# A change to a kernel

A Trainium2 kernel in raw Bass. Each change is traced through the code before it is run; then its result is given, and at the end why.

## The inputs

From the reference program:

~~~python
kernel_name = 'mk_gnn_ffn_d1_gnn_r8_162dd4'
~~~

The reference program's inputs, by name, type and shape:

~~~text
x: float32 [1250, 768]
src: int32 [21250]
dst: int32 [21250]
L0_gnn_W1: float32 [768, 2048]
L0_gnn_att_src1: float32 [4, 512]
L0_gnn_att_dst1: float32 [4, 512]
L0_gnn_b1: float32 [2048]
L0_gnn_W2: float32 [2048, 768]
L0_gnn_att_src2: float32 [1, 768]
L0_gnn_att_dst2: float32 [1, 768]
L0_gnn_b2: float32 [768]
L0_ffn_Wr: float32 [768, 8]
L0_ffn_w1: float32 [8, 768, 384]
L0_ffn_w3: float32 [8, 768, 384]
L0_ffn_w2: float32 [8, 384, 768]
L0_ffn_s1: float32 [768, 384]
L0_ffn_s3: float32 [768, 384]
L0_ffn_s2: float32 [384, 768]
~~~

## The kernel

This version passes the check below. Parts that the changes do not touch are left out, as marked.

~~~python
from contextlib import ExitStack
import numpy as np
import concourse.bass as bass
from concourse import mybir
ALU = mybir.AluOpType
ACT = mybir.ActivationFunctionType
AX = mybir.AxisListType
F32 = mybir.dt.float32
F16 = mybir.dt.float16
BF16 = mybir.dt.bfloat16
I32 = mybir.dt.int32
U32 = mybir.dt.uint32
SX = 64.0
SW = 1024.0
SA = 256.0
NEG = -1.0e30
EPS = 1e-5
SLOPE = 0.2
def build(nc, x, src, dst, W1, as1, ad1, b1, W2, as2, ad2, b2, Wr, w1, w3, w2, s1, s3, s2, out):
    N, D = x.shape
    NE = src.shape[0]
    H, C = as1.shape
    E, _, INNER = w1.shape
    T = 125
    NT = N // T
    KD = D // 128
    CH = C // 128
    NCH = H * CH
    KI = INNER // 128
    CAP = -(-N * 2 * 5 // (E * 4))
# ... lines 31 to 37 stand in the diff
    XGN = 8
    TC = 5
    BLK = [(0, 417), (417, 417), (834, 416)]
    TB = [range(0, 4), range(4, 7), range(7, NT)]
    DB = [(0, 500), (500, 375), (875, 375)]
    NB = len(DB)
    NG = NB * (CH + 1)
    NTMP = 5
    assert NT * T == N and NE % T == 0 and SLOTS % 4 == 0
# ... lines 47 to 71 stand in the diff
        names[0] += 1
        return nc.alloc_sbuf_tensor_at(f"sb{names[0]}", list(shape), dt, offset=BASE + off)
    o_ct, o_p, o_h, o_e = 0, 25024, 75040, 116000
# ... lines 75 to 89 stand in the diff
    TMP = at(o, [T, NTMP, 500], F32); o += 10016
    MSKL = [at(o + 5024 * b, [T, 2, N], BF16) for b in range(2)]
    MSK = MSKL[0]
# ... lines 93 to 98 left out
    AR1 = at(o, [T, 2, C], F32); o += 4096
    o_y = o
# ... lines 101 to 105 left out
    o_a = o
# ... lines 107 to 115 stand in the diff
    W2S.append(at(o_a, [128, 2, D], F16))
    HT = [at(o, [128, 2, NCH, T], F16) for o in (o_t, o_h1, o_h1 + 8000, o_y)]
# ... lines 118 to 128 left out
    WS = [at(58368 + b * 27648, [128, 2, 3 * 2304], F16) for b in range(2)]
# ... lines 130 to 145 left out
    def small(shape, dt):
        nonlocal o
        size = int(np.prod(shape[1:])) * {F32: 4, I32: 4, U32: 4, F16: 2, BF16: 2}[dt]
        t = at(o, shape, dt)
        o += -(-size // 32) * 32
        assert BASE + o <= 229344, o
        return t
    idf = small([128, 128], F32)
    idh = small([128, 128], F16)
    idb = small([128, 128], BF16)
    ones = small([T, 128], F16)
    io392 = at(o_w2s + 30720, [T, SLOTS], F16)
# ... lines 158 to 169 stand in the diff
    SEL = small([12, NB, 2], F32)
    AL = small([T, 2, H + 1, NT], F32)
    ALF = small([T, H + 1, NT], F32)
    MX = small([T, NT], F32)
    ZZ = small([T, NT], F32)
    MM = small([T, NT], F32)
    AA = small([T, 2, NT], F32)
    TR = small([2 * NT, T], F32)
    CS = small([T, NC], F32)
# ... lines 179 to 195 left out
    WK = mid([T, 2, NT], F32)
    CA = mid([T, 3, 2, NT], F32)
# ... lines 198 to 202 left out
    WSL = mid([GP, 4, E], F32)
# ... lines 204 to 207 left out
    tokid = mid([T, NT], F32)
# ... lines 209 to 216 stand in the diff
    MSKD = dram("mask_d", [NT, T, N], BF16)
# ... lines 218 to 223 left out
    with ctx:
        PS = ctx.enter_context(nc.psum_tensor("PS", [128, 8, 512], F32))
# ... lines 226 to 234 left out
        def sem(name):
            return ctx.enter_context(nc.semaphore(name))
        s_const = sem("consts_made")
        s_edges = sem("edges_loaded")
        s_x = [sem(f"x_loaded{b}") for b in range(3)]
        s_bias = sem("biases_loaded")
# ... lines 241 to 247 stand in the diff
        s_xn = sem("x_normalised")
        s_xT = sem("x_transposed")
        s_xth = sem("xT_hi_made")
        s_xtl = sem("xT_lo_made")
        s_xts = [sem(f"xT_slot{b}") for b in range(3)]
# ... lines 253 to 256 left out
        s_proj = sem("projection_done")
        s_hh = sem("h_hi_made")
        s_hl = sem("h_used")
# ... lines 260 to 266 stand in the diff
        s_go = sem("general_onehot_made")
        s_gu = sem("general_onehot_used")
        s_gd = sem("general_chunk_done")
        s_gk = sem("general_chunk_kept")
        s_ctok = sem("counts_final")
        s_mt = sem("mask_transposed")
        s_mm = sem("mask_made")
        s_ms = [sem(f"mask_stored{b}") for b in range(2)]
        s_ml = [sem(f"masks_loaded{b}") for b in range(2)]
        s_vp = sem("v2_product_made")
        s_va = sem("v2_sum_made")
# ... lines 278 to 306 left out
        s_vs = sem("v2_split")
        s_w2g = [sem(f"w2_in_slot{b}") for b in range(3)]
# ... lines 309 to 332 left out
        s_sg = sem("silu_made")
        s_gx = sem("gate_times_up")
        s_ah = sem("act_hi")
        s_alo = sem("act_lo")
# ... lines 337 to 351 left out
        s_ed = sem("expert_down_done")
# ... lines 353 to 360 left out
        def w1_in(h, k):
# ... lines 362 to 364 left out
            return WST[:, u % 2, 0:C], s_wst[u % 2], 16 * (u // 2 + 1 + (1 - u % 2))
        def step(h, b, i):
# ... lines 367 to 372 stand in the diff
            return (0, 2, 6)[j % 3]
# ... lines 374 to 391 stand in the diff
                return range(g - NG + W2_EARLY, g - NG + W2_EARLY + 1)
# ... lines 393 to 402 left out
        def _(sp):
# ... lines 404 to 409 left out
            sp.dma_start(W1F[:, :, :], W1[:, 0:C].rearrange("(k p) c -> p k c", p=128)).then_inc(s_wst[0], 16)
            with nc.allow_non_contiguous_dma(reason="one small column load"):
                sp.dma_start(b1c[:, :], b1.rearrange("(c p) -> p c", p=128)).then_inc(s_bias, 16)
# ... lines 413 to 421 stand in the diff
                for r in ROWS:
                    n = r.stop - r.start
                    sp.dma_start(AR1[r, 0, :], as1[h:h + 1, :].to_broadcast([n, C])).then_inc(s_arep, 16)
                    sp.dma_start(AR1[r, 1, :], ad1[h:h + 1, :].to_broadcast([n, C])).then_inc(s_arep, 16)
            def load_w1_rows(h, ks):
                for k in ks:
                    load_w(w1_use(h, k), W1[128 * k:128 * k + 128, C * h:C * h + C])
            def store_xt(i):
                sp.wait_ge(s_xtl, i + 1)
# ... lines 431 to 442 stand in the diff
            def load_v2(ch):
                if ch >= 3:
# ... lines 445 to 461 stand in the diff
                sp.wait_ge(s_ald, 16 * (h + 1))
# ... lines 463 to 491 left out
            def store_h1(k):
                h, b = divmod(k, NB)
                j0, nj = TB[b].start, len(TB[b])
                sp.wait_ge(s_y6, CH * (k + 1))
                for part in range(2):
# ... lines 497 to 507 stand in the diff
                    sp.dma_start(MSKD[j, r], MSK[r, j % 2, :]).then_inc(s_ms[j % 2], 16)
# ... lines 509 to 522 left out
            for h in range(H):
                if h + 1 < H:
# ... lines 525 to 533 left out
                    if h + 2 < H:
                        load_al(h + 2)
                        load_w1_rows(h + 2, range(2))
                    load_masks(h + 1, 3)
# ... lines 538 to 543 stand in the diff
                            load_masks(h + 2, t)
                    else:
# ... lines 546 to 552 stand in the diff
                    store_h1(NB * h + 1)
# ... lines 554 to 637 left out
        def _(pool):
            made = [0]
            def link(ins):
                made[0] += 1
                ins.then_inc(s_const, 1)
                pool.wait_ge(s_const, made[0])
            for t in (idf, idh, idb):
# ... lines 645 to 681 stand in the diff
                nc.gpsimd.tensor_tensor(X2[:, j, :], X2[:, j, :], B2R[:, :], ALU.add).then_inc(s_xb, 1)
            pool.wait_ge(s_at2, NT)
            link(nc.gpsimd.memset(TRI[:, :], 1.0))
            link(nc.gpsimd.affine_select(out=TRI[:, :], in_=TRI[:, :], compare_op=ALU.is_gt, fill=0.0,
                                         base=0, pattern=[[-1, T]], channel_multiplier=1))
            link(nc.gpsimd.iota(io392[:, :], [[1, SLOTS]], base=0, channel_multiplier=0,
                                allow_small_or_imprecise_dtypes=True))
            if SLOTS > CAP:
                link(nc.gpsimd.memset(io392[:, CAP:SLOTS], -1.0))
            link(nc.gpsimd.iota(tokid[:, :], [[1, NT]], base=0, channel_multiplier=0,
                                allow_small_or_imprecise_dtypes=True))
# ... lines 693 to 749 left out
        def _(act):
            A = nc.scalar.activation
# ... lines 752 to 754 left out
            def w1_hi(h, ks):
                for k in ks:
                    if h and k == 0:
                        act.wait_ge(s_proj, NT * h)
                    w, arrived, value = w1_in(h, k)
                    act.wait_ge(arrived, value)
                    A(W1S[:, k, 0, :], w, ACT.Copy, scale=SW).then_inc(s_wh, 1)
            def h_hi(h, i):
# ... lines 763 to 772 stand in the diff
                if i >= 3:
                    act.wait_ge(s_xts[i % 3], 16 * (i // 3))
                b = 6 - 2 * (i % 2)
                A(XTR[:, i % 3, 0].rearrange("p (a k) n -> p a (k n)", a=2), PS[:, b:b + 2, 0:375],
# ... lines 777 to 796 stand in the diff
                if i == 0 and b == 0:
# ... lines 798 to 801 left out
                A(TMP[:, q % NTMP, 0:n], ROW[:, 1, lo:lo + n], ACT.Identity, bias=ALF[:, h, i:i + 1]).then_inc(s_p1, 1)
# ... lines 803 to 807 left out
            def p_hi(h, b, i):
                q = step(h, b, i)
                lo, n = DB[b]
                act.wait_ge(s_p4, q + 1)
                if h and i < NT - 1:
                    act.wait_ge(s_pf, (NT - 1) * (NB * (h - 1) + b) + i + 1)
# ... lines 814 to 820 stand in the diff
                for u in range(p_made[h], min(p_made[h] + n, NT * NB + 2)):
                    if u == 0:
                        p_branch(h, 0, 0)
                    if u + 1 < NT * NB:
                        p_branch(h, *divmod(u + 1, NT))
                    if u < NT * NB:
                        p_exp(h, *divmod(u, NT))
                    if 1 <= u <= NT * NB:
                        p_hi(h, *divmod(u - 1, NT))
                p_made[h] = min(p_made[h] + n, NT * NB + 2)
# ... lines 831 to 853 left out
            def w2_hi(ch):
# ... lines 855 to 857 left out
                act.wait_ge(s_w2g[u % 3], 16 * (u // 3 + 1))
                A(W2S[ch][:, 0, :], W2G[u % 3][:, :], ACT.Copy, scale=SW).then_inc(s_w2h, 1)
            for j in range(NT):
                act.wait_ge(s_mt, j + 1)
                if j >= 2:
# ... lines 863 to 878 stand in the diff
                    b, c = g // (CH + 1), g % (CH + 1) - 1
                    cur = CUR_STEPS[h][g]
# ... lines 881 to 995 left out
        def _(dve):
            V = nc.vector
            made = [0]
            def link(ins):
                made[0] += 1
                ins.then_inc(s_dve, 1)
                dve.wait_ge(s_dve, made[0])
            dve.wait_ge(s_edges, 32)
            link(V.tensor_copy(EF[:, :, :], ED[:, :, :, :].rearrange("q s a p -> q s (a p)")))
            link(V.tensor_scalar(EQ[:, 0, :], EF[:, 0, :], 1.0 / T, 0.5 / T - 0.5, ALU.mult, ALU.add))
# ... lines 1006 to 1021 stand in the diff
                        V.bn_stats(BSt[:, i, a, :], X[:, i, DH * a:DH * a + DH]).then_inc(s_dve, 1)
                        made[0] += 1
                dve.wait_ge(s_dve, made[0])
# ... lines 1025 to 1039 left out
            def w1_lo(h, ks):
                for k in ks:
# ... lines 1042 to 1059 stand in the diff
                b = 6 - 2 * (i % 2)
                V.tensor_tensor(XTR[:, i % 3, 1].rearrange("p (a k) n -> p a (k n)", a=2), PS[:, b:b + 2, 0:375],
                                XTR[:, i % 3, 0].rearrange("p (a k) n -> p a (k n)", a=2), ALU.subtract
# ... lines 1063 to 1121 stand in the diff
                if h == 0:
                    dve.wait_ge(s_mm, j + 1)
                    mask, junk = MSK[:, j % 2, :], MSKL[1][:, 0, :]
                    if j:
                        dve.wait_ge(s_mu, j)
                else:
# ... lines 1128 to 1134 stand in the diff
                aD = AL[:, 1, h, :]
                link(V.tensor_tensor(ZZ[:, :], MX[:, :], aD, ALU.add))
                link(V.scalar_tensor_tensor(MM[:, :], ZZ[:, :], SLOPE, ZZ[:, :], ALU.mult, ALU.max))
                link(V.tensor_tensor(AA[:, 0, :], aD, MM[:, :], ALU.subtract))
                V.scalar_tensor_tensor(AA[:, 1, :], aD, SLOPE, MM[:, :], ALU.mult, ALU.subtract).then_inc(s_aa, 1)
# ... lines 1140 to 1163 left out
            def p_steps(h, n):
                for u in range(p_made[h], min(p_made[h] + n, NT * NB + 2)):
                    if u < NT * NB:
                        p_leaky(h, *divmod(u, NT))
                    if 1 <= u <= NT * NB:
                        p_count(h, *divmod(u - 1, NT))
                    if 2 <= u:
                        p_lo(h, *divmod(u - 2, NT))
                p_made[h] = min(p_made[h] + n, NT * NB + 2)
# ... lines 1173 to 1199 left out
            def h1_lo(h, b, c):
# ... lines 1201 to 1204 left out
                V.scalar_tensor_tensor(H1O[k % 2][:, 1, 0:nj, c, :], YB[:, y % 3, 0:n].rearrange("p (j n) -> p j n", n=T),
                                       SX, H1O[k % 2][:, 0, 0:nj, c, :], ALU.mult, ALU.subtract).then_inc(s_y6, 1)
            def w2_lo(ch):
                dve.wait_ge(s_w2h, ch + 1)
                V.scalar_tensor_tensor(W2S[ch][:, 1, :], W2G[(NCH + ch) % 3][:, :], SW, W2S[ch][:, 0, :], ALU.mult,
                                       ALU.subtract).then_inc(s_w2l, 1)
            for h in range(H):
# ... lines 1212 to 1218 stand in the diff
                for g in range(NG):
                    b, c = g // (CH + 1), g % (CH + 1) - 1
# ... lines 1221 to 1225 left out
                    if h + 1 < H and g == ROW_AT:
# ... lines 1227 to 1232 stand in the diff
                    if c >= 0:
# ... lines 1234 to 1311 left out
            x2t_lo(NT - 1)
# ... lines 1313 to 1319 stand in the diff
            V.tensor_tensor(LG[:, :, :], LG[:, :, :], RK[:, 0, :].unsqueeze(2).to_broadcast([T, NT, E]),
                            ALU.subtract).then_inc(s_lgm, 1)
            def gate_up(n, w):
                dve.wait_ge(s_sg, n + 1)
# ... lines 1324 to 1442 left out
        def _(pe):
            M = nc.tensor.matmul
            def mm3(out_, lhs, rhs, first, last):
# ... lines 1446 to 1452 stand in the diff
                    ins = nc.tensor.transpose(PS[0:T, 7, ET * a + 85 * q:ET * a + 85 * q + 85],
                                              EK[:, a, T * q:T * q + T], idf[0:85, 0:85])
            ins.then_inc(s_once, 1)
            for i in range(NT):
# ... lines 1457 to 1463 left out
                ins.then_inc(s_xT, 1)
# ... lines 1465 to 1473 stand in the diff
                    for k in range(KD):
                        ins = mm3(PS[0:T, 6 + i % 2, :], lambda a: XTR[:, v % 3, a, k, :],
                                  lambda b: W1S[:, k, b, :], k == 0, k == KD - 1)
                    ins.then_inc(s_proj, 1)
# ... lines 1478 to 1483 left out
            def chain_shift(h):
                pe.wait_ge(s_aa, h + 1)
                nc.tensor.transpose(PS[0:2 * NT, 5, 0:T], AA[:, :, :].rearrange("p a i -> p (a i)"),
# ... lines 1487 to 1522 stand in the diff
                b = 2 * (j % 3)
# ... lines 1524 to 1663 left out
            def rank_rows(r):
# ... lines 1665 to 1670 left out
                for lo in range(0, N, 512):
                    w = min(512, N - lo)
# ... lines 1673 to 1681 stand in the diff
                return ins
            pe.wait_ge(s_wgl, 2)
            for n in range(9):
                m, b = divmod(n, 3)
                lo, w = BLK[b]
# ... lines 1687 to 1732 left out
            for e in range(E):
# ... lines 1734 to 1743 left out
                for c in range(4):
                    g = 4 * e + c
                    if e + 1 < E:
# ... lines 1747 to 1760 stand in the diff
_OUTS = [((1250, 768), 'float32')]
def kernel(**inputs):
# ... lines 1763 to 1768 left out
    for name in _INS:
        a = _np.ascontiguousarray(inputs[name])
        arrays[f"in_{name}_dram"] = a
        args.append(nc.dram_tensor(f"in_{name}_dram", a.shape, _mybir.dt.from_np(a.dtype), kind="ExternalInput").ap())
    for i, (shape, dtype) in enumerate(_OUTS):
        dt = _mybir.dt.from_np(_np.dtype(dtype))
        args.append(nc.dram_tensor(f"out_{i}_dram", shape, dt, kind="ExternalOutput").ap())
# ... lines 1776 to 1778 left out
~~~

## The check

Each version is built for the chip and then run in the instruction-level simulator with its race detector on. The run must end, and the outputs must be finite and agree with the reference within bounds. A version can fail by a data race, a semaphore race, a deadlock, NaN or inf, wrong values, a read of memory that it has not written, or a refusal by the build. The simulator fills memory that was never written with NaN and refuses most reads of bytes that still belong to an earlier tile.

## Change 1, to the kernel above

~~~diff
--- before.py
+++ after.py
@@ -31,7 +31,7 @@
     SLOTS = CAP + CAP % 2
     SC = SLOTS // 4
     DH = D // 2
-    RO, RG, PG = 12, 4, 2
+    RO, RG, PG = 8, 2, 2
     GP = 112
     RANKS = [0, 0, 0, 0, 3, 6, 9, 12, 16, 20]
     TK_AT = 4
@@ -47,25 +47,19 @@
     ET = NE // T
     DC = 50
     NC = N // DC
-    GC = 5
-    GT = ET // (NC // GC)
-    PADT = 4
     MARGIN = 250
     KC = NT * DC
-    window = []
-    for c in range(GC):
-        lo = (c * DC * NE // N - MARGIN) // T
-        hi = -(-((c + 1) * DC * NE // N + MARGIN) // T)
-        window.append((lo + PADT, hi + PADT))
-    assert window[0][0] >= 0 and window[-1][1] <= GT + 2 * PADT
-    KT = ET + 2 * PADT
-    selfs = [sorted({(c * DC) // T, (c * DC + DC - 1) // T}) for c in range(GC)]
-    jobs = [[("e", t) for t in range(*window[c])] + [("s", t) for t in selfs[c]] for c in range(GC)]
-    NJ = sum(len(j) for j in jobs)
-    KA = KT + NT
-    TOTAL = NE + N
+    SP = 512
+    KA = ET + 1
+    assert ET % 2 == 0 and KC <= SP
+    reach = [(max(0, c * DC * NE // N - MARGIN) // T, min(ET, -(-((c + 1) * DC * NE // N + MARGIN) // T)))
+             for c in range(NC)]
+    met = [[c for c in range(NC) if reach[c][0] <= t < reach[c][1]] for t in range(ET)]
+    assert all(1 <= len(m) <= 2 for m in met)
+    TOTAL = NE
     PIECES = [(0, 2), (2, 5), (5, NT)]
     OLP = -(-KA // NT)
+    Q0 = 7
     BASE = 16512
     names = [0]
     def at(off, shape, dt):
@@ -75,15 +69,13 @@
     CT = at(o_ct, [T, NT, N], F16)
     P = at(o_p, [T, NT, 2, N], F16)
     OL = at(o_p, [T, KA, T], F16)
-    XA = at(o_p, [T, NT, D], F32)
-    W1F = at(o_p + 30720, [128, KD, C], F32)
     HB = [at(o_h + b * 20480, [T, NT, 2, C], F16) for b in range(2)]
     ED = at(o_h + 20480, [85, 2, 2, T], I32)
     EF = at(o_h + 20480 + 2048, [85, 2, 2 * T], F32)
     EQ = at(o_h + 20480 + 4096, [85, 2, 2 * T], I32)
     EG = at(o_h + 20480 + 6144, [85, 2, 2 * T], F32)
     EK = at(o_h + 20480 + 8192, [85, 2, 2 * T], F32)
-    OR = at(o_h + 20480, [T, RO, KC], F16)
+    OR = at(o_h + 20480, [T, RO, 2, KC], F16)
     o = o_e
     ROW = at(o, [T, 2, N], F32); o += 10016
     o_t = o
@@ -107,9 +99,15 @@
     ROWM = at(o, [T, N], F32); o += 5024
     assert o <= 207008, o
     A2W = at(o_a - 2016, [12, 500], F32)
-    WV = [at(o_e + 3072 * b, [128, D], F32) for b in range(3)]
-    A2R = at(o_t, [128, 2, D], F32)
-    VP = [at(o_t + 6144 + 3072 * b, [128, D], F32) for b in range(2)]
+    XA = at(o_y, [T, NT, D], F32)
+    assert o_y + 4 * NT * D <= o
+    W1F = at(o_ct, [128, KD, C], F32)
+    BS1 = at(o_ct + 12288, [T, NT, 2, 6], F32)
+    MV1 = at(o_ct + 12800, [T, NT, 2], F32)
+    WV = [at(o_y + 3072 * b, [128, D], F32) for b in range(3)]
+    A2R = at(o_y + 9216, [128, 2, D], F32)
+    VP = [at(o_y + 15360 + 3072 * b, [128, D], F32) for b in range(4)]
+    assert o_y + 15360 + 4 * 3072 <= o
     W2S = [at(o_w2s + 3072 * i, [128, 2, D], F16) for i in range(9)]
     assert o_w2s + 9 * 3072 <= o_y
     W2S += [at(o_h + 3072 * i, [128, 2, D], F16) for i in range(6)]
@@ -158,12 +156,13 @@
     io8 = small([T, E], F32)
     LG = small([T, NT, E], F32)
     o_k = o_h + 20480 + 16000
-    iok = at(o_k, [T, KC], F16)
-    iot = at(o_k + 1024, [T, T], F16)
-    KEY = at(o_k + 1280, [T, KA], F32)
-    SLO = at(o_k + 2048, [T, KA], F32)
-    onesf = at(o_k + 2816, [T, 128], F32)
-    QI = at(o_k + 3328, [T, NT], I32)
+    iok = at(o_k, [T, 2, KC], F16)
+    iot = at(o_k + 2048, [T, T], F16)
+    KEY = at(o_k + 2304, [T, KA], F32)
+    SLO = at(o_k + 3072, [T, KA], F32)
+    onesf = at(o_k + 3840, [T, 128], F32)
+    assert o_k + 3840 + 512 <= o_e
+    big = small([T, 1], F32)
     b1c = small([128, NCH], F32)
     V2F = small([128, NCH, 2], F32)
     V2S = small([128, NCH, 20], F16)
@@ -209,8 +208,6 @@
     rowid = mid([T, NT], F32)
     MV = mid([T, NT, 2], F32)
     assert o <= 207008, o
-    BS1 = at(o_h + 20480 + 14336, [T, NT, 2, 6], F32)
-    MV1 = at(o_h + 20480 + 15360, [T, NT, 2], F32)
     def dram(name, shape, dt):
         return nc.dram_tensor(name, list(shape), dt, kind="Internal").ap()
     XTD = dram("xt_d", [NT, 128, 2 * KD * T], F16)
@@ -241,7 +238,6 @@
         s_once = sem("keys_then_total_on_tensor_engine")
         s_a2v = sem("a2_loaded")
         s_dve = sem("dve_step")
-        s_act = sem("act_step")
         s_keys = sem("keys_made")
         s_var = sem("variance_made")
         s_sd = sem("deviation_made")
@@ -260,7 +256,8 @@
         s_ol = sem("source_onehots_made")
         s_or = sem("pair_onehot_made")
         s_cm = sem("pair_onehot_used")
-        s_k2 = sem("keys_advanced")
+        s_slo = sem("sources_in_tile_made")
+        s_od = sem("source_differences_made")
         s_ce = sem("chunk_kept")
         s_cs = sem("count_sum_steps")
         s_pf = sem("p_tile_free")
@@ -367,6 +364,10 @@
             return NT * (NB * h + b) + i
         def ht_use(j):
             return (HT[0], s_ht[0], 16) if j == 0 else (HT[1 + (j - 1) % 3], s_ht[1 + (j - 1) % 3], 16 * (1 + (j - 1) // 3))
+        def x_tile(h, q):
+            return (Q0 + q) % NT if h == 0 else q
+        def x_use(h, q):
+            return Q0 + NT * h + q
         def max_row(h):
             return ROWM[:, :] if 0 < h < H else ROW[:, 0, :]
         def bank2(j):
@@ -374,18 +375,18 @@
         def mask_use(h, j):
             u = (NT // 2) * (h - 1) + j // 2
             return u % 2, 32 * (u // 2 + 1)
-        PJ_STEPS = [2, 1, 1, 0]
-        CUR_STEPS = [[3, 3, 2, 2, 2, 2, 2, 2, 0, 0, 0, 0, 0, 0, 0],
+        PJ_STEPS = [[0, 0, 0, 0, 2, 2, 2, 2, 2, 2], [1] * NT, [1] * NT]
+        CUR_STEPS = [[3, 3, 2, 2, 2, 2, 2, 2, 2, 0, 0, 0, 0, 0, 0],
                      [2, 2, 2, 2, 2, 2, 2, 0, 0, 0, 0, 0, 0, 0, 0],
                      [2, 2, 2, 2, 2, 2, 2, 0, 0, 0, 0, 0, 0, 0, 0],
                      [3, 3, 3, 3, 2, 2, 2, 0, 0, 0, 0, 0, 0, 0, 0]]
         MAX_STEPS = [0, 0, 2, 2, 2, 2, 2, 0, 0, 0, 0, 0, 0, 0, 0]
-        NEXT_STEPS = [[0, 0, 0, 0, 0, 0, 0, 0, 0, 0, 1, 2, 2, 2, 2],
-                      [0, 0, 0, 0, 0, 0, 0, 0, 0, 0, 1, 2, 2, 2, 2],
-                      [0, 0, 0, 0, 0, 0, 0, 0, 0, 0, 2, 2, 3, 3, 3]]
+        NEXT_STEPS = [[0, 0, 0, 0, 0, 0, 0, 0, 0, 0, 0, 2, 2, 2, 2],
+                      [0, 0, 0, 0, 0, 0, 0, 0, 0, 0, 0, 2, 2, 2, 2],
+                      [0, 0, 0, 0, 0, 0, 0, 0, 0, 0, 0, 3, 3, 3, 3]]
         W2_EARLY = 8
         W1_AT = {3: 0, 4: 1, 5: 2, 6: 3, 7: 4, 8: 5}
-        ROW_AT, SHIFT_AT = 1, 8
+        ROW_AT, SHIFT_AT = 1, 10
         P2_STEPS = [0, 0, 0, 0, 6, 6, 6, 6, 6, 2]
         def w2_at(h, g):
             if h == H - 1 and g >= NG - W2_EARLY:
@@ -413,9 +414,6 @@
             def load_w(u, view):
                 sp.wait_ge(s_wl, KD + max(u - 1, 0))
                 sp.dma_start(WST[:, u % 2, :], view).then_inc(s_wst[u % 2], 16)
-            def load_w1(h):
-                load_al(h)
-                load_w1_rows(h, range(KD))
             def load_al(h):
                 if h:
                     sp.wait_ge(s_hl, NT * h)
@@ -431,12 +429,12 @@
                 sp.dma_start(XTD[i], XTR[:, i % 3].rearrange("p a k n -> p (a k n)")).then_inc(s_xts[i % 3], 16)
             def slot_uses(v):
                 return 16 * (v // 3 + 1)
-            def load_xt(h, i):
-                v = NT + NT * h + i
+            def load_xt(h, q):
+                v = x_use(h, q)
+                i = x_tile(h, q)
                 if v - 3 < NT:
                     sp.wait_ge(s_xts[v % 3], slot_uses(v - 3))
-                else:
-                    sp.wait_ge(s_proj, v - 3 - NT + 1)
+                sp.wait_ge(s_proj, v - 3 - Q0 + 1)
                 if h == 0:
                     sp.wait_ge(s_xts[i % 3], slot_uses(i))
                 sp.dma_start(XTR[:, v % 3].rearrange("p a k n -> p (a k n)"), XTD[i]).then_inc(s_xts[v % 3], 16)
@@ -445,17 +443,19 @@
                     sp.wait_ge(s_vp, 2 * (ch - 2))
                 sp.dma_start(WV[ch % 3][:, :], W2[128 * ch:128 * ch + 128, :]).then_inc(s_w2g[ch % 3], 16)
             load_al(0)
+            for i in range(NT):
+                store_xt(i)
+            sp.wait_ge(s_xT, NT)
             sp.dma_start(A2R[:, 0, :], as2.to_broadcast([128, D])).then_inc(s_a2v, 16)
             sp.dma_start(A2R[:, 1, :], ad2.to_broadcast([128, D])).then_inc(s_a2v, 16)
-            for i in range(NT):
-                store_xt(i)
             for ch in range(3):
                 load_v2(ch)
-            for i in range(NT):
-                load_xt(0, i)
-                load_v2(3 + i)
-            for ch in range(3 + NT, NCH):
+            for q in range(3, NT):
+                load_xt(0, q)
+            load_w1_rows(1, range(2))
+            for ch in range(3, 8):
                 load_v2(ch)
+            load_al(1)
             def chain_row(h):
                 sp.wait_ge(s_alc, h + 1)
                 sp.dma_start(ALD[h], TR[0:NT, :]).then_inc(s_ald, 16)
@@ -497,11 +497,12 @@
                     sp.dma_start(H1D[j0:j0 + nj, :, part, CH * h:CH * h + CH, :].rearrange("j p c n -> p j (c n)"),
                                  H1O[k % 2][:, part, 0:nj, :, :].rearrange("p j c n -> p j (c n)")
                                  ).then_inc(s_h1s[k % 2], 16)
-            load_w1(1)
-            sp.wait_ge(s_vp, 2 * NCH)
             chain_row(0)
+            load_w1_rows(1, range(2, KD))
             for i in range(3):
                 load_xt(1, i)
+            for ch in range(8, NCH):
+                load_v2(ch)
             for j in range(NT):
                 sp.wait_ge(s_mm, j + 1)
                 for r in ROWS:
@@ -538,6 +539,7 @@
                     load_masks(h + 1, 4)
                     if h + 2 < H:
                         load_w1_rows(h + 2, range(2, KD))
+                    store_h1(NB * h)
                     chain_shift(h + 1)
                     if h + 2 < H:
                         for t in range(2):
@@ -546,7 +548,6 @@
                         sp.dma_start(WRG[:, :, :], Wr.rearrange("(k p) e -> p k e", p=128)).then_inc(s_wrl, 16)
                         for ch in range(3):
                             load_w2(ch)
-                    store_h1(NB * h)
                     if h + 2 < H:
                         for i in range(3):
                             load_xt(h + 2, i)
@@ -645,37 +646,42 @@
                 link(nc.gpsimd.memset(t[:, :], 0.0))
                 link(nc.gpsimd.affine_select(out=t[:, :], in_=t[:, :], compare_op=ALU.not_equal, fill=1.0,
                                              base=0, pattern=[[-1, 128]], channel_multiplier=1))
-            link(nc.gpsimd.iota(iok[:, :], [[1, KC]], base=0, channel_multiplier=0,
+            link(nc.gpsimd.iota(iok[:, :, :], [[SP, 2], [1, KC]], base=0, channel_multiplier=0,
                                 allow_small_or_imprecise_dtypes=True))
             link(nc.gpsimd.iota(iot[:, :], [[1, T]], base=0, channel_multiplier=0,
                                 allow_small_or_imprecise_dtypes=True))
             link(nc.gpsimd.memset(ones[:, :], 1.0))
             link(nc.gpsimd.memset(onesf[:, :], 1.0))
-            link(nc.gpsimd.memset(KEY[:, 0:KT], -1.0))
-            link(nc.gpsimd.memset(SLO[:, 0:KT], -1.0))
-            link(nc.gpsimd.iota(SLO[:, KT:KA], [[0, NT]], base=0, channel_multiplier=1,
-                                allow_small_or_imprecise_dtypes=True))
-            link(nc.gpsimd.iota(MX[:, :], [[T, NT]], base=0, channel_multiplier=1,
-                                allow_small_or_imprecise_dtypes=True))
-            link(nc.gpsimd.iota(ZZ[:, :], [[T + DC, NT]], base=0, channel_multiplier=1,
-                                allow_small_or_imprecise_dtypes=True))
+            link(nc.gpsimd.memset(KEY[:, ET:KA], -1.0))
+            link(nc.gpsimd.memset(SLO[:, ET:KA], -1.0))
+            link(nc.gpsimd.memset(big[:, :], -NEG))
             link(nc.gpsimd.memset(SEL[:, :, :], 0.0))
             for part in range(2):
                 link(nc.gpsimd.affine_select(out=SEL[:, :, :], in_=SEL[:, :, :], compare_op=ALU.not_equal, fill=1.0,
                                              base=-2 * part, pattern=[[-4, NB], [-1, 2]], channel_multiplier=1))
+            pool.wait_ge(s_slo, 1)
+            for i in range(NT):
+                a, b = OLP * i, min(OLP * (i + 1), KA)
+                nc.gpsimd.tensor_tensor(OL[:, a:b, :], iot[:, :].unsqueeze(1).to_broadcast([T, b - a, T]),
+                                        SLO[:, a:b].unsqueeze(2).to_broadcast([T, b - a, T]), ALU.subtract
+                                        ).then_inc(s_od, 1)
+            def v2_products(chs):
+                for ch in chs:
+                    pool.wait_ge(s_w2g[ch % 3], 16 * (ch // 3 + 1))
+                    for a in range(2):
+                        k = 2 * ch + a
+                        if k >= 4:
+                            pool.wait_ge(s_va, k - 3)
+                        nc.gpsimd.tensor_tensor(VP[k % 4][:, :], WV[ch % 3][:, :], A2R[:, a, :], ALU.mult
+                                                ).then_inc(s_vp, 1)
             pool.wait_ge(s_a2v, 32)
-            for ch in range(NCH):
-                pool.wait_ge(s_w2g[ch % 3], 16 * (ch // 3 + 1))
-                for a in range(2):
-                    k = 2 * ch + a
-                    if k >= 2:
-                        pool.wait_ge(s_va, k - 1)
-                    nc.gpsimd.tensor_tensor(VP[a][:, :], WV[ch % 3][:, :], A2R[:, a, :], ALU.mult).then_inc(s_vp, 1)
+            v2_products(range(5))
             for k in range(KD):
                 w = w1_in(1, k)[0]
                 pool.wait_ge(s_wh, KD + k + 1)
                 link(nc.gpsimd.tensor_scalar(w, w, SW, None, ALU.mult))
                 nc.gpsimd.tensor_tensor(W1S[:, k, 1, :], w, W1S[:, k, 0, :], ALU.subtract).then_inc(s_wl, 1)
+            v2_products(range(5, NCH))
             pool.wait_ge(s_bias, 48)
             for j in range(NT):
                 pool.wait_ge(s_xr[j], 32)
@@ -763,10 +769,11 @@
                 act.wait_ge(s_proj, NT * h + i + 1)
                 if h >= 2 and i == 0:
                     act.wait_ge(s_att, NG * (h - 1))
-                A(HB[h % 2][:, i, 0, :], PS[0:T, 6 + i % 2, :], ACT.Copy, scale=1.0 / SW).then_inc(s_hh, 1)
+                A(HB[h % 2][:, x_tile(h, i), 0, :], PS[0:T, 6 + i % 2, :], ACT.Copy, scale=1.0 / SW
+                  ).then_inc(s_hh, 1)
             def v2_sum(k):
                 act.wait_ge(s_vp, k + 1)
-                A(VP[k % 2][:, :], VP[k % 2][:, :], ACT.Copy, scale=SW, accum_out=V2F[:, k // 2, k % 2:k % 2 + 1]
+                A(VP[k % 4][:, :], VP[k % 4][:, :], ACT.Copy, scale=SW, accum_out=V2F[:, k // 2, k % 2:k % 2 + 1]
                   ).then_inc(s_va, 1)
             for i in range(NT):
                 act.wait_ge(s_xT, i + 1)
@@ -777,20 +784,20 @@
                   ACT.Copy).then_inc(s_xth, 1)
                 if 4 <= i < 4 + KD:
                     w1_hi(0, (i - 4,))
-            k = 0
+            summed = 0
             for i in range(NT):
                 h_hi(0, i)
-                while k * NT < 2 * NCH * (i + 1):
-                    v2_sum(k)
-                    k += 1
-            act.sem_inc(s_ce, 1)
+                if i >= 4:
+                    v2_sum(summed)
+                    summed += 1
             w1_hi(1, range(KD))
-            with act.Fori(0, NC // GC) as g:
-                for c in range(GC):
-                    act.wait_ge(s_cm, 1 + g * NJ + sum(len(j) for j in jobs[:c + 1]))
-                    A(CT[:, :, bass.ds((GC * g + c) * DC, DC)],
-                      PS[0:T, c, 0:KC].rearrange("p (i n) -> p i n", n=DC), ACT.Copy,
-                      accum_out=CS[:, bass.ds(GC * g + c, 1)]).then_inc(s_ce, 1)
+            for c in range(NC):
+                act.wait_ge(s_cm, reach[c][1])
+                A(CT[:, :, c * DC:c * DC + DC], PS[0:T, c % 4, 0:KC].rearrange("p (i n) -> p i n", n=DC), ACT.Copy,
+                  accum_out=CS[:, c:c + 1]).then_inc(s_ce, 1)
+                if c >= 4 and c % 4 < 3:
+                    v2_sum(summed)
+                    summed += 1
             def p_branch(h, b, i):
                 q = step(h, b, i)
                 lo, n = DB[b]
@@ -814,7 +821,7 @@
                 elif h:
                     act.wait_ge(s_att, NG * (h - 1) + (CH + 1) * (b + 1))
                 if q == 0:
-                    act.wait_ge(s_ctok, 1)
+                    act.wait_ge(s_ctok, 2)
                 A(P[:, i, 0, lo:lo + n], TMP[:, q % NTMP, 0:n], ACT.Copy).then_inc(s_p5, 1)
             p_made = [0] * (H + 1)
             def p_steps(h, n):
@@ -863,16 +870,17 @@
                     act.wait_ge(s_ms[j % 2], 32 * (j // 2))
                     act.wait_ge(s_mu, j - 1)
                 A(MSK[:, j % 2, :].rearrange("p (a i n) -> p a i n", a=2, n=T), blocks16(PH, T, 2 * (j % 3)),
-                  ACT.Relu, bias=1.0, scale=-1.0).then_inc(s_act, 1)
-                act.wait_ge(s_act, j + 1)
-                A(MSK[:, j % 2, :], MSK[:, j % 2, :], ACT.Copy, scale=NEG).then_inc(s_mm, 1)
+                  ACT.Relu, bias=big[:, :], scale=NEG).then_inc(s_mm, 1)
                 if j % 3 == 2:
                     h_hi(1, j // 3)
             for h in range(H):
                 if h + 1 < H:
                     for i in range(NT // 3 if h == 0 else 0, NT):
                         h_hi(h + 1, i)
-                        p_steps(h, PJ_STEPS[h])
+                        if h == 0 and i == NT // 3:
+                            for k in range(summed, 2 * NCH):
+                                v2_sum(k)
+                        p_steps(h, PJ_STEPS[h][i])
                 else:
                     p_steps(h, 2)
                 for g in range(NG):
@@ -1006,16 +1014,13 @@
             link(V.tensor_scalar(EQ[:, 1, :], EF[:, 1, :], 1.0 / DC, 0.5 / DC - 0.5, ALU.mult, ALU.add))
             link(V.tensor_copy(EG[:, :, :], EQ[:, :, :]))
             link(V.scalar_tensor_tensor(EK[:, 1, :], EG[:, 0, :], -float(T), EF[:, 0, :], ALU.mult, ALU.add))
-            link(V.scalar_tensor_tensor(EK[:, 0, :], EG[:, 1, :], 1000.0 - DC, EF[:, 1, :], ALU.mult, ALU.add))
+            link(V.scalar_tensor_tensor(EK[:, 0, :], EG[:, 1, :], float(SP - DC), EF[:, 1, :], ALU.mult, ALU.add))
             V.scalar_tensor_tensor(EK[:, 0, :], EG[:, 0, :], float(DC), EK[:, 0, :], ALU.mult, ALU.add
                                    ).then_inc(s_keys, 1)
-            dve.wait_ge(s_const, 15)
-            link(V.tensor_scalar(QI[:, :], MX[:, :], 1.0 / DC, 0.5 / DC - 0.5, ALU.mult, ALU.add))
-            link(V.tensor_copy(MM[:, :], QI[:, :]))
-            link(V.scalar_tensor_tensor(KEY[:, KT:KA], MM[:, :], 1000.0 - DC, ZZ[:, :], ALU.mult, ALU.add))
+            dve.wait_ge(s_const, 13)
             dve.wait_ge(s_once, 1)
-            link(V.tensor_copy(KEY[:, PADT:PADT + ET], PS[0:T, 7, 0:ET]))
-            link(V.tensor_copy(SLO[:, PADT:PADT + ET], PS[0:T, 7, ET:2 * ET]))
+            V.tensor_copy(SLO[:, 0:ET], PS[0:T, 7, ET:2 * ET]).then_inc(s_slo, 1)
+            link(V.tensor_copy(KEY[:, 0:ET], PS[0:T, 7, 0:ET]))
             def norm(X, BSt, MVt, tiles, turn):
                 for i in tiles:
                     for a in range(2):
@@ -1042,18 +1047,19 @@
                     dve.wait_ge(s_wh, KD * h + k + 1)
                     V.scalar_tensor_tensor(W1S[:, k, 1, :], w1_in(h, k)[0], SW, W1S[:, k, 0, :], ALU.mult,
                                            ALU.subtract).then_inc(s_wl, 1)
-            def h_lo(h, i):
-                q = NT * h + i
-                if i == 0:
+            def h_lo(h, q):
+                i = x_tile(h, q)
+                n = NT * h + q
+                if q == 0:
                     dve.wait_ge(s_arep, 64 * (h + 1))
-                dve.wait_ge(s_hh, q + 1)
+                dve.wait_ge(s_hh, n + 1)
                 for a in range(2):
-                    V.tensor_tensor_reduce(HB[h % 2][:, i, 1, :], PS[0:T, 6 + i % 2, :], AR1[:, a, :],
+                    V.tensor_tensor_reduce(HB[h % 2][:, i, 1, :], PS[0:T, 6 + q % 2, :], AR1[:, a, :],
                                            1.0 / (SX * SW), 0.0, ALU.mult, ALU.add, AL[:, a, h, i:i + 1]
                                            ).then_inc(s_dve, 1)
                     made[0] += 1
                     dve.wait_ge(s_dve, made[0])
-                V.scalar_tensor_tensor(HB[h % 2][:, i, 1, :], PS[0:T, 6 + i % 2, :], 1.0 / SW,
+                V.scalar_tensor_tensor(HB[h % 2][:, i, 1, :], PS[0:T, 6 + q % 2, :], 1.0 / SW,
                                        HB[h % 2][:, i, 0, :], ALU.mult, ALU.subtract).then_inc(s_hl, 1)
             for i in range(NT):
                 dve.wait_ge(s_xth, i + 1)
@@ -1063,59 +1069,52 @@
                                 ).then_inc(s_xtl, 1)
                 if 4 <= i < 4 + KD:
                     w1_lo(0, (i - 4,))
-            dve.wait_ge(s_xT, NT)
-            for i in range(NT):
-                a, b = OLP * i, min(OLP * (i + 1), KA)
-                V.tensor_tensor(OL[:, a:b, :], iot[:, :].unsqueeze(1).to_broadcast([T, b - a, T]),
-                                SLO[:, a:b].unsqueeze(2).to_broadcast([T, b - a, T]), ALU.is_equal
-                                ).then_inc(s_ol, 1)
-                h_lo(0, i)
+            for q in range(NT):
+                h_lo(0, q)
+                a, b = OLP * q, min(OLP * (q + 1), KA)
+                dve.wait_ge(s_od, q + 1)
+                V.tensor_scalar(OL[:, a:b, :], OL[:, a:b, :], 0.0, None, ALU.is_equal).then_inc(s_ol, 1)
             def chain_row(h):
                 dve.wait_ge(s_alt, h + 1)
                 if h:
                     dve.wait_ge(s_aad, 16 * h)
                 V.tensor_copy(TR[0:NT, :], PS[0:NT, 5, 0:T]).then_inc(s_alc, 1)
             chain_row(0)
-            with dve.Fori(0, NC // GC) as g:
-                n = 0
-                for c in range(GC):
-                    for kind, t in jobs[c]:
-                        col = (t + GT * g) if kind == "e" else (KT + t + 2 * g)
-                        if n == 0:
-                            dve.wait_ge(s_cm, g * NJ + 1)
-                        elif n >= RO and n % RG == 0:
-                            dve.wait_ge(s_cm, g * NJ + n - RO + RG + 1)
-                        V.tensor_scalar(OR[:, n % RO, :], iok[:, :], 1000.0 * c, KEY[:, bass.ds(col, 1)],
-                                        ALU.add, ALU.is_equal).then_inc(s_or, 1)
-                        n += 1
-                dve.wait_ge(s_or, (g + 1) * NJ)
-                V.tensor_scalar(KEY[:, :], KEY[:, :], -1000.0 * GC, None, ALU.add).then_inc(s_k2, 1)
-                dve.wait_ge(s_k2, g + 1)
-            dve.wait_ge(s_ce, 1 + NC)
+            for t in range(ET):
+                if t >= RO and t % RG == 0:
+                    dve.wait_ge(s_cm, t - RO + RG)
+                c, w = met[t][0], len(met[t])
+                V.tensor_scalar(OR[:, t % RO, 0:w, :], iok[:, 0:w, :], float(SP * c), KEY[:, t:t + 1], ALU.add,
+                                ALU.is_equal).then_inc(s_or, 1)
+            dve.wait_ge(s_ce, NC)
             V.tensor_reduce(MX[:, 0:1], CS[:, :], AX.X, ALU.add).then_inc(s_cs, 1)
             dve.wait_ge(s_once, 2)
             V.tensor_copy(flag[:, :], PS[:, 7, 0:1]).then_inc(s_cs, 1)
             dve.wait_ge(s_cs, 2)
             total = dve.value_load(flag[0:1, 0:1])
             with dve.If(total != TOTAL):
-                V.tensor_scalar(KEY[:, :], KEY[:, :], 1000.0 * NC, None, ALU.add).then_inc(s_gk, 1)
-                dve.wait_ge(s_gk, 1)
                 with dve.Fori(0, NC) as c:
-                    with dve.Fori(0, KA // 2) as t:
+                    with dve.Fori(0, ET // 2) as t:
                         for u in range(2):
-                            dve.wait_ge(s_gu, 1 + c * KA + 2 * t + u)
-                            V.tensor_scalar(OR[:, u, :], iok[:, :], 0.0, KEY[:, bass.ds(2 * t + u, 1)],
+                            dve.wait_ge(s_gu, 1 + c * ET + 2 * t + u)
+                            V.tensor_scalar(OR[:, u, 0, :], iok[:, 0, :], 0.0, KEY[:, bass.ds(2 * t + u, 1)],
                                             ALU.add, ALU.is_equal).then_inc(s_go, 1)
                     dve.wait_ge(s_gd, c + 1)
                     V.tensor_copy(CT[:, :, bass.ds(c * DC, DC)],
                                   PS[0:T, 5, 0:KC].rearrange("p (i n) -> p i n", n=DC)).then_inc(s_gk, 1)
-                    V.tensor_scalar(KEY[:, :], KEY[:, :], -1000.0, None, ALU.add).then_inc(s_gk, 1)
-                    dve.wait_ge(s_gk, 2 * c + 3)
-            V.tensor_copy(MX[:, 0:1], CS[:, 0:1]).then_inc(s_ctok, 1)
-            dve.wait_ge(s_va, 2 * NCH)
-            link(V.memset(V2S[:, :, :], 0.0))
-            link(V.tensor_copy(V2S[:, :, 8:10], V2F[:, :, :]))
-            V.tensor_tensor(V2S[:, :, 10:12], V2F[:, :, :], V2S[:, :, 8:10], ALU.subtract).then_inc(s_vs, 1)
+                    V.tensor_scalar(KEY[:, :], KEY[:, :], -float(SP), None, ALU.add).then_inc(s_gk, 1)
+                    dve.wait_ge(s_gk, 2 * c + 2)
+            flat = CT[:, :, :].rearrange("p i n -> p (i n)")
+            own = flat[:, 0:(NT - 1) * (N + T)].rearrange("p (i n) -> p i n", n=N + T)[:, :, 0:T]
+            V.tensor_tensor(own, own, idh[0:T, 0:T].unsqueeze(1).to_broadcast([T, NT - 1, T]), ALU.add
+                            ).then_inc(s_ctok, 1)
+            own = flat[:, (NT - 1) * (N + T):NT * N]
+            V.tensor_tensor(own, own, idh[0:T, 0:T], ALU.add).then_inc(s_ctok, 1)
+            def v2_split():
+                dve.wait_ge(s_va, 2 * NCH)
+                link(V.memset(V2S[:, :, :], 0.0))
+                link(V.tensor_copy(V2S[:, :, 8:10], V2F[:, :, :]))
+                V.tensor_tensor(V2S[:, :, 10:12], V2F[:, :, :], V2S[:, :, 8:10], ALU.subtract).then_inc(s_vs, 1)
             def chain_max(h, j):
                 if j == 0:
                     dve.wait_ge(s_row, 32 * (h + 1))
@@ -1128,7 +1127,7 @@
                     slot, value = mask_use(h, j)
                     dve.wait_ge(s_ml[slot], value)
                     mask = junk = MSKL[slot][:, j % 2, :]
-                V.tensor_tensor_reduce(junk, mask, max_row(h), 1.0, 3.0 * NEG, ALU.add, ALU.max,
+                V.tensor_tensor_reduce(junk, max_row(h), mask, 1.0, 3.0 * NEG, ALU.subtract, ALU.max,
                                        MX[:, j:j + 1]).then_inc(s_mu, 1)
             def chain_shift(h):
                 dve.wait_ge(s_mu, NT * (h + 1))
@@ -1212,7 +1211,7 @@
                 if h + 1 < H:
                     for i in range(NT // 3 if h == 0 else 0, NT):
                         h_lo(h + 1, i)
-                        p_steps(h, PJ_STEPS[h])
+                        p_steps(h, PJ_STEPS[h][i])
                 else:
                     p_steps(h, 2)
                 maxed = 0
@@ -1227,6 +1226,8 @@
                         chain_row(h + 1)
                     if h + 1 < H and g == SHIFT_AT:
                         chain_shift_rows(h + 1)
+                    if h == 0 and g == CH:
+                        v2_split()
                     p_steps(h, cur // 2)
                     if h + 1 < H:
                         p_steps(h + 1, NEXT_STEPS[h][g] // 2)
@@ -1313,7 +1314,7 @@
             ffn_lo(0, 1)
             ffn_lo(0, 2)
             dve.wait_ge(s_lg, 1)
-            dve.wait_ge(s_const, 25 + KD)
+            dve.wait_ge(s_const, 23 + KD)
             link(V.tensor_scalar(LG[:, :, :], PS[0:T, 5, 0:NT * E].rearrange("p (j e) -> p j e", e=E),
                                  1.0 / (SX * SW), None, ALU.mult))
             link(V.tensor_reduce(RK[:, 0, :], LG[:, :, :], AX.X, ALU.max))
@@ -1446,7 +1447,7 @@
                 for a, b in ((0, 0), (0, 1), (1, 0)):
                     ins = M(out_, lhs(a), rhs(b), start=first and a + b == 0, stop=last and a == 1)
                 return ins
-            pe.wait_ge(s_const, 15)
+            pe.wait_ge(s_const, 13)
             pe.wait_ge(s_keys, 1)
             for a in range(2):
                 for q in range(2):
@@ -1465,9 +1466,10 @@
             def proj(h, tiles=range(NT)):
                 pe.wait_ge(s_wl, KD * (h + 1))
                 for i in tiles:
-                    v = NT + NT * h + i
-                    pe.wait_ge(s_xts[v % 3], 16 * (v // 3 + 1))
-                    if i == 0 and h == 0:
+                    v = x_use(h, i)
+                    if v >= NT:
+                        pe.wait_ge(s_xts[v % 3], 16 * (v // 3 + 1))
+                    elif i == 0:
                         pe.wait_ge(s_xtl, NT)
                     if NT * h + i >= 2:
                         pe.wait_ge(s_hl, NT * h + i - 1)
@@ -1487,36 +1489,33 @@
                                     idf[0:T, 0:T]).then_inc(s_aat, 1)
             proj(0)
             chain_row(0)
-            pe.wait_ge(s_ol, NT)
-            pe.sem_inc(s_cm, 1)
             pe.sem_inc(s_gu, 1)
-            with pe.Fori(0, NC // GC) as g:
-                n = 0
-                for c in range(GC):
-                    pe.wait_ge(s_ce, 1 + GC * g)
-                    for q, (kind, t) in enumerate(jobs[c]):
-                        col = (t + GT * g) if kind == "e" else (KT + t + 2 * g)
-                        if n % PG == 0:
-                            pe.wait_ge(s_or, g * NJ + min(n + PG, NJ))
-                        ins = M(PS[0:T, c, 0:KC], OL[:, bass.ds(col, 1), :], OR[:, n % RO, :], start=q == 0,
-                                stop=q == len(jobs[c]) - 1)
-                        ins.then_inc(s_cm, 1)
-                        n += 1
+            for t in range(ET):
+                if t % OLP == 0:
+                    pe.wait_ge(s_ol, t // OLP + 1)
+                if t % PG == 0:
+                    pe.wait_ge(s_or, min(t + PG, ET))
+                for w, c in enumerate(met[t]):
+                    if t == reach[c][0] and c >= 4:
+                        pe.wait_ge(s_ce, c - 3)
+                    ins = M(PS[0:T, c % 4, 0:KC], OL[:, t, :], OR[:, t % RO, w, :], start=t == reach[c][0],
+                            stop=t == reach[c][1] - 1)
+                ins.then_inc(s_cm, 1)
             pe.wait_ge(s_cs, 1)
             M(PS[:, 7, 0:1], onesf[:, :], MX[:, 0:1], start=True, stop=True).then_inc(s_once, 1)
             pe.wait_ge(s_cs, 2)
             total = pe.value_load(flag[0:1, 0:1])
             with pe.If(total != TOTAL):
                 with pe.Fori(0, NC) as c:
-                    pe.wait_ge(s_gk, 2 * c + 1)
-                    M(PS[0:T, 5, 0:KC], OL[:, 0, :], iok[:, :], start=True, stop=False)
-                    with pe.Fori(0, KA // 2) as t:
+                    pe.wait_ge(s_gk, 2 * c)
+                    M(PS[0:T, 5, 0:KC], OL[:, ET, :], iok[:, 0, :], start=True, stop=False)
+                    with pe.Fori(0, ET // 2) as t:
                         for u in range(2):
-                            pe.wait_ge(s_go, c * KA + 2 * t + u + 1)
-                            M(PS[0:T, 5, 0:KC], OL[:, bass.ds(2 * t + u, 1), :], OR[:, u, :], start=False,
+                            pe.wait_ge(s_go, c * ET + 2 * t + u + 1)
+                            M(PS[0:T, 5, 0:KC], OL[:, bass.ds(2 * t + u, 1), :], OR[:, u, 0, :], start=False,
                               stop=False).then_inc(s_gu, 1)
-                    M(PS[0:T, 5, 0:KC], OL[:, 0, :], iok[:, :], start=False, stop=True).then_inc(s_gd, 1)
-            pe.wait_ge(s_ctok, 1)
+                    M(PS[0:T, 5, 0:KC], OL[:, ET, :], iok[:, 0, :], start=False, stop=True).then_inc(s_gd, 1)
+            pe.wait_ge(s_ctok, 2)
             for j in range(NT):
                 if j >= 3:
                     pe.wait_ge(s_mm, j - 2)
@@ -1673,9 +1672,14 @@
                     ins = M(PSF[0:T, 512 * t + lo:512 * t + lo + w], O3T[k][:, T * j:T * j + T],
                             S3T[:, lo:lo + w], start=True, stop=True)
                 ins.then_inc(s_rr, 1)
-            def down(lhs, wb, o_):
+            def down(lhs, wb, o_, made=None):
                 for q in range(2):
                     for m in range(KI):
+                        if made is not None and q == 0:
+                            pe.wait_ge(s_sg, made + KI)
+                            pe.wait_ge(s_alo, made + m + 1)
+                        elif made is not None:
+                            pe.wait_ge(s_gx, made + KI)
                         ins = mm3(o_(q), lambda a: lhs(a, m),
                                   lambda r: wb[:, r, 2 * HALF + D * m + DH * q:2 * HALF + D * m + DH * q + DH],
                                   m == 0, m == KI - 1)
@@ -1747,14 +1751,12 @@
                         for r in ((0, 1), (2,), (3,), ())[c]:
                             rows_T(4 * (e + 1) + r)
                     if c == 0:
-                        pe.wait_ge(s_alo, 9 + KI * (e + 1))
-                        pe.wait_ge(s_gx, 9 + KI * (e + 1))
                         pe.wait_ge(s_wgl, 3 * (e + 2))
                     if g >= 2:
                         pe.wait_ge(s_yo, g - 1)
                     b = 6 if c % 2 == 0 else 0
                     down(lambda a, m: AE[e % 2][:, a, m, SC * c:SC * c + SC], wb,
-                         lambda q: PS[0:SC, b + q, 0:DH]).then_inc(s_ed, 1)
+                         lambda q: PS[0:SC, b + q, 0:DH], 9 + KI * e if c == 0 else None).then_inc(s_ed, 1)
 _INS = ['x', 'src', 'dst', 'L0_gnn_W1', 'L0_gnn_att_src1', 'L0_gnn_att_dst1', 'L0_gnn_b1', 'L0_gnn_W2',
         'L0_gnn_att_src2', 'L0_gnn_att_dst2', 'L0_gnn_b2', 'L0_ffn_Wr', 'L0_ffn_w1', 'L0_ffn_w3', 'L0_ffn_w2',
         'L0_ffn_s1', 'L0_ffn_s3', 'L0_ffn_s2']
~~~

### Trace

1. Hunks in order, no judgement.
   - RO/RG become 8/2.
   - The grouped edge and self-loop windows become `reach`/`met` over ET tiles. `SP = 512`, `KA = ET + 1`, `Q0 = 7`.
   - XA moves to `o_y`; W1F, BS1 and MV1 move into CT's space. WV, A2R and four VP move to `o_y`. OR becomes [T,8,2,KC]; the `o_k` block is laid out again and `big` is added.
   - s_act and s_k2 go; s_slo and s_od come.
   - `x_tile`/`x_use` rotate head 0's tiles. The step tables and SHIFT_AT change.
   - SP's load order changes; Pool takes OL's subtraction; `v2_products` is split.
   - ACT count chunks are unrolled with V2 sums between them, and the mask becomes one ACTIVATE.
   - DVE gets new pair one-hots, the identity add into CT, and `v2_split`.
   - PE gets a new count loop and finer waits in `down`.

2. Sizes. ED's [85,2,2,T] gives 170 edge tiles, so NE = 21250, ET = 170, KA = 171, NC = 25, KC = 500, OLP = 18.
   - OL takes 171*250 = 42750 bytes from 25024, ending at 67774, below 75040.
   - OR takes 8*2*500*2 = 16000 bytes, exactly up to `o_k` = 111520.
   - iok's 2000 fit in 2048, iot's 250 end at 2298, KEY ends at 2304+684 = 2988, SLO at 3756, and onesf at 4352, which is 115872, under 116000. No overlap.

3. Keys. `EK[:, 0]` becomes 512*(dst//50) + dst%50 + 50*(src//125), with an in-chunk part of at most 499. iok holds 0..499 and 512..1011, all exact in F16. Adding 512*c with c = `met[t][0]` makes row w match chunk c+w, provided `met` is consecutive.
   - reach[0] = (0,9), reach[1] = (4,16), reach[2] = (11,23), reach[3] starts at 18.
   - A chunk ends 2.8 tiles before chunk c+2's window starts, before rounding, so one or two chunks meet each tile. The asserts hold.

4. Constant counter. The three identities give 6 links, iok 7, iot 8, ones 9, onesf 10, KEY 11, SLO 12, big 13. `wait_ge(s_const, 13)` covers all of these buffers for DVE and PE. Three links went and one came, so 25+KD to 23+KD agrees. ACT reads `big` only after s_mt, which PE increments after its own wait for 13.

5. OL. DVE writes `SLO[:, 0:ET]` and increments s_slo; Pool subtracts into F16 and increments s_od; DVE waits `s_od >= q+1` and compares in place. Differences are small integers, exact in F16. Column 170 is iot+1, never zero, so it becomes an all-zero column as the fallback needs. PE's `wait_ge(s_ol, t // OLP + 1)` gives 1 at t = 0 and 10 at t = 162, matching the pieces.

6. Count ring. DVE at t = 8 waits s_cm >= 2; slots 0 and 1 were used by tiles 0 and 1. At t = 168 it waits 162, covering tiles 160 and 161. PE increments once per tile, on its last matmul. The Trainium skill says matmuls complete in program order, so that increment covers both.
   - Banks are c%4, and two open chunks lie in neighbouring banks, so one chunk's start does not clear the other's bits.
   - Chunk 4 starts at t = 25 with s_ce >= 1; ACT's chunk 0 needs s_cm >= 9, already reached. No cycle here.

7. Rotated projection. Uses 7, 8, 9 sit in slots 1, 2, 0, just where tiles 7, 8, 9 were written. Use 10 reloads tile 0 into slot 1: it waits s_xts[1] >= 48 (three stores) and s_proj >= 1, and the load takes it to 64, which is PE's 16*(10//3+1). Use 12 in slot 0 goes from 64 to 80, again PE's value. Use 17 (head 1) waits s_proj >= 8, the projection of use 14 in the same slot, and reaches 96. HB and AL are indexed through `x_tile`, the PSUM bank by q on all three engines.

8. Could the V2 chain deadlock? ACT makes sums 0..5 at i = 4..9. Pool's first five chunks end at k = 9, needing s_va >= 6: reached. SP's `load_v2(7)` needs s_vp >= 10: reached. Pool then needs ACT's w1_hi(1), whose rows 2..5 SP loads after chain_row(0); that waits on no count chunk in the printed lines.
   - ACT's chunk loop makes sums at c = 4,5,6,8,...,24, sixteen of them, so s_va = 22.
   - SP's last load, ch 15, needs s_vp >= 26; product k = 25 needs s_va >= 22. It is met exactly, so SP reaches the mask stores.
   - Sums 22..31 run at i = 3 of head 0, before any p step. No cycle.

9. Moved buffers. WV and A2R overwrite XA only after SP's `wait_ge(s_xT, NT)`. VP follows s_a2v. CT overwrites W1F, BS1 and MV1 only after s_cm, which PE increments after proj(0) waited on s_wl = KD and on the transposes. Later users of `o_y` such as the attention outputs follow P, which ACT makes after the sums in its FIFO queue. The lines allocating between `o_w2s` and `o_a` are left out, so XTR's and W1S's offsets cannot be added up. W2S's 27648-byte span below `o_y` leaves room for them.

10. The identity add. The self-loop of (p, i) lies at i*1250 + 125*i + p = 1375*i + p. The first nine come from the [9,1375] view, the last from 12375..12499. ACT's writes of CT are done by `s_ce >= NC`.
   - Does DVE's own `p_count` read CT with only program order behind it? The Trainium skill warns that this order is not enough.
   - PE waits s_ctok >= 2 before the mask transposes, ACT's s_mm follows s_mt, and `chain_max` waits `s_mm`. The row maxima precede the p steps, so DVE has a completion chain back to its add.

11. Mask. relu(1e30 - 1e30*count) is 1e30 for count 0 and 0 for count 1 or more, finite in BF16. The reduction now does `max_row(h)` minus mask, the same value as before. The DRAM copies for later heads take the same form and the same subtract.

12. Steps, each head needing 32. Head 0: 12+20. Heads 1 and 2: 8+10+14. Head 3: 12+2+18. Block 0 needs 12 steps by g = 0, block 1 needs 22 by g = 5, block 2 needs 32 by g = 10. Head 0 has 12, 24 and 32. NEXT steps begin at g = 11, after SHIFT_AT = 10. SP's earlier `store_h1(NB * h)` needs only block 0's outputs, well before g = 10.

13. `v2_split` runs on DVE at head 0, g = 4, before that group's p steps. PE's s_vs wait is left out, so its place is not settled by the text. The input wait s_va >= 32 is met by step 8.

14. `down` at c = 0. The q = 0 half writes bank 6 after all silu reads and takes m after `s_alo >= made+m+1`; q = 1 writes bank 7 after all gate products. made+KI = 9+KI*(e+1) is the old total. The gate and up banks are not printed, but the split fits gate in 6 and up in 7. The fallback's s_gk values, 2c for PE and 2c+2 for DVE, also agree, and TOTAL = NE drops the self-loops consistently with step 10.

15. Weighing: no printed line fails. The riskiest new access is DVE's read-modify-write of CT, closed by `pe.wait_ge(s_ctok, 2)` through s_mt and s_mm back to DVE. The tightest count is s_va = 22 against product 25, which just holds. What remains is in unprinted lines: s_vs on PE, the gate/up banks, and the offsets before `o_y`. A pass is forecast.

Verdict before the run: it passes the check (chance of passing: 77 in 100).

### Result

The version passed the check.

## Why change 1 passed

A near version read memory that it had not written, or went out of bounds:

~~~text
RuntimeError: Attempt to read data for sbuf tensor sb34_82 (id: 39) accessed memory that's potentially conflicting with
  - sb1_49 (line 67, 
~~~

From that version to this one:

~~~diff
--- before.py
+++ after.py
@@ -105,5 +105,4 @@
     BS1 = at(o_ct + 12288, [T, NT, 2, 6], F32)
     MV1 = at(o_ct + 12800, [T, NT, 2], F32)
-    CTD = at(o_ct, [T, NT, N + T], F16)
     WV = [at(o_y + 3072 * b, [128, D], F32) for b in range(3)]
     A2R = at(o_y + 9216, [128, 2, D], F32)
@@ -377,6 +376,6 @@
             u = (NT // 2) * (h - 1) + j // 2
             return u % 2, 32 * (u // 2 + 1)
-        PJ_STEPS = [[0, 0, 0, 0, 1, 2, 2, 2, 2, 2], [1] * NT, [1] * NT]
-        CUR_STEPS = [[3, 3, 3, 2, 2, 2, 2, 2, 2, 0, 0, 0, 0, 0, 0],
+        PJ_STEPS = [[0, 0, 0, 0, 2, 2, 2, 2, 2, 2], [1] * NT, [1] * NT]
+        CUR_STEPS = [[3, 3, 2, 2, 2, 2, 2, 2, 2, 0, 0, 0, 0, 0, 0],
                      [2, 2, 2, 2, 2, 2, 2, 0, 0, 0, 0, 0, 0, 0, 0],
                      [2, 2, 2, 2, 2, 2, 2, 0, 0, 0, 0, 0, 0, 0, 0],
@@ -823,5 +822,5 @@
                     act.wait_ge(s_att, NG * (h - 1) + (CH + 1) * (b + 1))
                 if q == 0:
-                    act.wait_ge(s_ctok, 1)
+                    act.wait_ge(s_ctok, 2)
                 A(P[:, i, 0, lo:lo + n], TMP[:, q % NTMP, 0:n], ACT.Copy).then_inc(s_p5, 1)
             p_made = [0] * (H + 1)
@@ -1106,6 +1105,10 @@
                     V.tensor_scalar(KEY[:, :], KEY[:, :], -float(SP), None, ALU.add).then_inc(s_gk, 1)
                     dve.wait_ge(s_gk, 2 * c + 2)
-            V.tensor_tensor(CTD[:, :, 0:T], CTD[:, :, 0:T], idh[0:T, 0:T].unsqueeze(1).to_broadcast([T, NT, T]),
-                            ALU.add).then_inc(s_ctok, 1)
+            flat = CT[:, :, :].rearrange("p i n -> p (i n)")
+            own = flat[:, 0:(NT - 1) * (N + T)].rearrange("p (i n) -> p i n", n=N + T)[:, :, 0:T]
+            V.tensor_tensor(own, own, idh[0:T, 0:T].unsqueeze(1).to_broadcast([T, NT - 1, T]), ALU.add
+                            ).then_inc(s_ctok, 1)
+            own = flat[:, (NT - 1) * (N + T):NT * N]
+            V.tensor_tensor(own, own, idh[0:T, 0:T], ALU.add).then_inc(s_ctok, 1)
             def v2_split():
                 dve.wait_ge(s_va, 2 * NCH)
@@ -1513,5 +1516,5 @@
                               stop=False).then_inc(s_gu, 1)
                     M(PS[0:T, 5, 0:KC], OL[:, ET, :], iok[:, 0, :], start=False, stop=True).then_inc(s_gd, 1)
-            pe.wait_ge(s_ctok, 1)
+            pe.wait_ge(s_ctok, 2)
             for j in range(NT):
                 if j >= 3:
~~~

The easiest place to break is the self-loop add into the finished counts. Those bytes were written by ACT under `CT` (`A(CT[:, :, c * DC:c * DC + DC], ...)`). The add must read them under that name.

It does: `flat = CT[:, :, :].rearrange("p i n -> p (i n)")`, then a view with step `N + T`. Element (p, i) of the diagonal sits at 1375*i + p. Nine blocks fit the [9, 1375] view (12375 of 12500 elements); the tenth is 12375..12499, hence the second add.

The near version declared `CTD = at(o_ct, [T, NT, N + T], F16)`, a second tensor at the same offset, 27500 bytes against `CT`'s 25000, and added through `CTD[:, :, 0:T]`. Its elements also end at 12499, so the bytes touched were the same. The message refuses a read for `sb34_82` that may conflict with `sb1_49`. `CT` is the first `at` call, so `sb1` is `CT`. The number of `sb34` cannot be recounted, since allocating lines are left out, but `CTD` is the only tensor that the diff removes, and the other tensors laid over `CT` stay in the version that passed, so `sb34` is `CTD`.

The deciding rule, from the message and the stated check, is that the simulator refuses most reads through one tensor of bytes that still belong to another. Order is kept separately by `dve.wait_ge(s_ce, NC)` before the add and `pe.wait_ge(s_ctok, 2)` after it.

On a chip. No chip run of this version is shown, and a pass in the simulator leaves that open.

The trace in hindsight. The forecast was right. Step 10 decided it: it placed the diagonal at 1375*i + p, split nine and one, and found the completion chain through `s_mt` and `s_mm`. It never stated that reading under the name `CT` is what makes the add legal, which is what the near run shows.

The recounted s_va = 22 against product 25, the 32 p steps per head and the slot values 64, 80 and 96 all hold.

Step 9 guessed at room below `o_y`, step 13 left the s_vs wait open, and step 14 guessed the gate and up banks. The pass shows no fault from any of the three in the simulator; it does not print the offsets, the wait or the banks. The fallback branch may not have been entered, so its counts are not shown by this run.

To carry over. When a change adds a strided access over a buffer placed by hand, check that it is a view of the tensor that wrote the bytes, not a second tensor declared at the same offset. Then check that the last block of the stride stays inside that tensor.
